# A change to a kernel

A Trainium2 kernel in raw Bass. Each change is traced through the code before it is run; then its result is given, and at the end why.

## The inputs

From the reference program:

~~~python
kernel_name = 'mk_adaln_d1_jaxref_r8_998096'
_drawn_inputs = setup_inputs
def setup_inputs(seed: int=0):
    np.random.seed(seed)
    _w = jnp.asarray
    def _L0_attn_setup():
        import jax, jax.numpy as jnp
        import numpy as np
        D_MODEL = 128
        NUM_HEADS = 16
        D_K = D_MODEL // NUM_HEADS
        ROPE_THETA = 10000.0
        def _apply_rope(t):
            S, dk = (t.shape[-2], t.shape[-1])
            inv_freq = 1.0 / ROPE_THETA ** (jnp.arange(0, dk, 2) / dk)
            angles = jnp.outer(jnp.arange(S), inv_freq)
            cos = jnp.repeat(jnp.cos(angles), 2, axis=-1).astype(t.dtype)
            sin = jnp.repeat(jnp.sin(angles), 2, axis=-1).astype(t.dtype)
            t_even = t[..., 0::2]
            t_odd = t[..., 1::2]
            t_rot = jnp.stack([-t_odd, t_even], axis=-1).reshape(t.shape)
            return t * cos + t_rot * sin
        key = jax.random.key(seed)
        kx, kq, kk, kv, ko = jax.random.split(key, 5)
        B, S = (4, 256)
        std = (2.0 / (D_MODEL + D_MODEL)) ** 0.5
        def w(k):
            return jax.random.truncated_normal(k, -3.0, 3.0, (D_MODEL, D_MODEL), jnp.float32) * std
        return {'x': jax.random.normal(kx, (B, S, D_MODEL), jnp.float32), 'Wq': w(kq), 'Wk': w(kk), 'Wv': w(kv), 'Wo': w(ko)}
    _L0_attn_in = _L0_attn_setup()
    def _L0_ffn_setup():
        import jax, jax.numpy as jnp
        import numpy as np
        import math
        N_EXP = 8
        TOP_K = 2
        CAPACITY_FACTOR = 1.25
        def _capacity(num_tokens):
            cap = math.floor(TOP_K * CAPACITY_FACTOR * num_tokens / N_EXP)
            cap += cap % 2
            return int(cap)
        key = jax.random.key(seed)
        k1, k2, k3, k4 = jax.random.split(key, 4)
        B, C, d = (4, 128, 128)
        x = jax.random.normal(k1, (B, C, d), dtype=jnp.float32)
        w_g = jax.random.normal(k2, (d, N_EXP), dtype=jnp.float32) * 0.02
        c_fc = jax.random.normal(k3, (N_EXP, d, 4 * d), dtype=jnp.float32) * 0.02
        c_proj = jax.random.normal(k4, (N_EXP, 4 * d, d), dtype=jnp.float32) * 0.02
        return {'x': x, 'w_g': w_g, 'c_fc': c_fc, 'c_proj': c_proj}
    _L0_ffn_in = _L0_ffn_setup()
    _L0_c = _w((lambda *s: np.random.randn(*s).astype(np.float32) * 0.05)(1, 128))
    _L0_wmod = _w((lambda *s: np.random.randn(*s).astype(np.float32) * 0.05)(128, 6 * 128) * 128 ** (-0.5))
    _d = {'L0_attn_x': _L0_attn_in['x'], 'L0_attn_Wq': _L0_attn_in['Wq'], 'L0_attn_Wk': _L0_attn_in['Wk'], 'L0_attn_Wv': _L0_attn_in['Wv'], 'L0_attn_Wo': _L0_attn_in['Wo'], 'L0_ffn_w_g': _L0_ffn_in['w_g'], 'L0_ffn_c_fc': _L0_ffn_in['c_fc'], 'L0_ffn_c_proj': _L0_ffn_in['c_proj'], 'L0_c': _L0_c, 'L0_wmod': _L0_wmod}
    _x0 = _d['L0_attn_x']
    _d['L0_attn_x'] = jax.random.normal(jax.random.fold_in(jax.random.key(seed), 1), (1, 2048, 128), dtype=_x0.dtype)
    del _x0
    return _d
def setup_inputs(seed=0):
    import zlib
    import numpy as np
    out = dict(_drawn_inputs(seed))
    spreads = {}
    factors = {'L0_attn_Wq': 2.929,
     'L0_attn_Wk': 2.835,
     'L0_ffn_w_g': 6.83,
     'L0_ffn_c_fc': 6.067,
     'L0_ffn_c_proj': 5.962}
    for name, (base, spread) in spreads.items():
        noise = np.random.default_rng([zlib.crc32(name.encode()), seed]).standard_normal(out[name].shape)
        drawn = base * np.exp(spread * noise) if base else spread * noise
        out[name] = jnp.asarray(drawn.astype(out[name].dtype))
    for name, factor in factors.items():
        out[name] = (out[name] * factor).astype(out[name].dtype)
    return out
~~~

## The kernel

This version passes the check below. Parts that the changes do not touch are left out, as marked.

~~~python
import numpy as np
import concourse.bass as bass
from concourse import mybir
from contextlib import ExitStack
P = 128
S = 2048
D = 128
H = 16
DK = D // H
NT = S // P
QB = 512
NB = S // QB
TB = QB // P
GH = 4
NG = H // GH
NPAIR = H // 2
E = 8
TOPK = 2
F = 4 * D
NF = F // P
CAP = 2 * int(1.25 * S) // E
CT = CAP // P
NSLOT = E * CAP
ROW = D + 2
NOWHERE = 1e6
SCALE = float(DK) ** -0.5
EPS = 1e-5
TERMS = [(0, 1), (0, 2), (0, 0), (1, 0), (2, 0), (1, 1)]
ROWS = DK * len(TERMS)
KROWS = ROWS + 3
DW = 2
AW = 3
PR = 16
D_KIND = ("mod", "q", "k", "max", "norm", "wo", "logit", "rank")
A_KIND = ("xt", "v", "negmax", "ot", "h2t", "score")
QW = 256
NC = S // QW
UT = QW // P
NU = NC * NG
MB = 4
def units():
    return [(c, g) for c in range(NC) for g in range(NG)]
def max_pieces(u):
    c, _ = units()[u]
    pieces = []
    for i in range(UT * c, UT * (c + 1)):
        b = i // TB
        pieces += [((a,), i, k0, QB) for k0 in range(0, QB * b, QB) for a in range(GH // 2)]
        keys = P * (i + 1) - QB * b
        if 2 * keys <= QB:
            pieces.append(((0, 1), i, QB * b, keys))
        else:
            pieces += [((a,), i, QB * b, keys) for a in range(GH // 2)]
    return pieces
def on_diagonal(u, kp):
    return kp == units()[u][0]
def key_columns(u, kp):
    return [(0, 0, QW), (QW, P, QW)] if on_diagonal(u, kp) else [(0, 0, QW), (QW, 0, QW)]
def score_columns(u, kp):
    at, lo, hi = key_columns(u, kp)[1]
    return at + hi - lo
BATCHES = [(TB * b, TB) for b in range(NB - 1)] + [(TB * (NB - 1), UT), (TB * (NB - 1) + UT, UT)]
BATCH_AFTER = {2 * b + 1: b for b in range(NB - 1)} | {NC - 2: NB - 1, NC - 1: NB}
ROUTES = [(0, TB * (NB - 1))] + BATCHES[NB - 1:]
LN_TILES = [slice(0, TB), slice(TB, 2 * TB), slice(2 * TB, NT)]
MAXR = ROUTES[0][1]
def epilogue(b):
    steps = [("norm", b, t) for t in range(0, BATCHES[b][1], 2)] + [("ot", b), ("wo", b), ("h2", b), ("h2t", b)]
    return steps + (routing(b - NB + 2) if b >= NB - 2 else [])
def routing(r):
    return [("logit", r), ("rank", r)] + [("scatter", r, m) for m in range(TOPK * ROUTES[r][1])]
def projections(b):
    steps = [("xn", b), ("xt", b), ("q", b), ("k", b)]
    if b >= 2:
        steps += [("split", b, n) for n in range(12)]
    return steps + [("v", b)]
LAUNCH_AT = {2: 4, 3: 12}
class Planner:
    ROW, COL, FULL = "row", "col", "full"
    SWITCH, DRAIN, SEEN = 0.1, 0.165, 0.095
    EXTRA = {"xt": (0.44, 0.65), "q": (1.72, 1.2), "k": (1.72, 1.2), "v": (0.86, 0.5), "norm": (0.88, 1.0),
             "ot": (0.44, 0.5), "wo": (0.86, 2.7), "h2t": (0.44, 0.65), "logit": (1.0, 5.0), "rank": (0.6, 6.0),
             "negmax": (0.12, 0.3)}
    def __init__(self):
# ... lines 85 to 87 left out
        self.pe = self.dve = self.act = self.pool = 0.0
        self.mode = self.ROW
        self.d_free, self.a_free = [0.0] * DW, [0.0] * AW
        self.nd = self.na = 0
# ... lines 92 to 96 left out
    def switch(self, mode):
        return self.SWITCH if mode != self.mode else 0.0
    def issue(self, mode, at, busy):
        self.mode = mode
        self.pe = at + busy
        return self.pe + self.DRAIN + self.SEEN
    def d_start(self, mode, ready=0.0):
        return max(self.pe + self.switch(mode), self.d_free[self.nd % DW], ready)
    def a_start(self, banks, mode, ready=0.0):
        return max([self.pe + self.switch(mode), ready] + [self.a_free[(self.na + n) % AW] for n in range(banks)])
    def d_use(self, seen, pace, last):
        start = max(self.dve, seen)
        self.dve = start + pace
        self.d_free[self.nd % DW] = start + last + 0.06
        self.nd += 1
    def a_use(self, seen, pace, last):
        start = max(self.act, seen)
        self.act = start + pace
        self.a_free[self.na % AW] = start + last + 0.06
        self.na += 1
        return start + last
    def piece(self, u, n, at):
        pairs, i, k0, keys = max_pieces(u)[n]
        masked = k0 + keys == P * (i + 1)
        columns = len(pairs) * keys
        seen = self.issue(self.ROW, at, columns / 2400 + 0.004 * len(pairs) + 0.112 * masked * len(pairs))
        self.d_use(seen, 0.064 + columns / 480, 0.155 + columns / 480)
        self.plan.append(("max", u, n))
        if n == len(max_pieces(u)) - 1:
            self.plan.append(("maxend", u))
            self.dve += 0.3
            self.pool = max(self.pool, self.dve + 0.1) + 1.5
            self.chains.append([self.pool + 0.1, [("negmax", u)]])
    def scores(self, u, kt, a, at):
        wide = score_columns(u, kt)
        seen = self.issue(self.ROW, at, wide / 2400 + 0.008 + 0.224 * on_diagonal(u, kt))
        for half in range(2):
            self.exp_end.append(self.a_use(seen, 0.05 + wide / 1200, 0.17 + wide / 1200) + 0.06)
        self.plan.append(("score", u, kt, a))
    def av_time(self, part):
        u, kt, n = part
        _, lo, hi = key_columns(u, kt)[n]
        return (hi - lo) / 600 - 0.02
# ... lines 140 to 153 left out
    def chain_start(self, chain):
        step = chain[1][0]
        if step[0] == "logit" and any(s[0] == "scatter" and s[1] < step[1] for c in self.chains for s in c[1]):
            return float("inf")
        if step[0] in D_KIND:
            return self.d_start(self.FULL, chain[0])
        if step[0] in A_KIND:
            return self.a_start(1, self.FULL, chain[0])
        return max(self.pe, chain[0])
# ... lines 163 to 186 left out
        chain[0] = end
        if not chain[1]:
            self.chains.remove(chain)
    def run(self):
# ... lines 191 to 193 left out
        while pieces or scores:
# ... lines 195 to 197 left out
            never = float("inf")
            at_max = self.d_start(self.ROW) if pieces else never
            if pieces and pieces[0][1] == 0 and pieces[0][0] % (2 * NG) == 0 and pieces[0][0] >= 4 * NG:
                at_max = max(at_max, self.rows_in.get(pieces[0][0] // (2 * NG), never))
            at_score = never
            if scores:
                u, kt, a = scores[0]
                t = len(self.exp_end)
                if u in self.score_ready and (t < PR or len(self.av_end) > (t - PR + 1) // GH):
                    at_score = self.a_start(2, self.ROW, self.score_ready[u])
                    if t >= PR:
                        at_score = max(at_score, self.av_end[(t - PR + 1) // GH] - 0.4)
            chain = min(self.chains, key=lambda c: (self.chain_start(c), c[0])) if self.chains else None
            at_chain = self.chain_start(chain) if chain else never
            at_av, end_av = never, never
            done = len(self.av_end)
            if groups and len(self.exp_end) >= GH * (done + 1):
# ... lines 215 to 217 left out
                end_av = at_av + self.av_time(groups[0]) + self.SWITCH
            soon = min(at_max, at_score, at_chain, at_av)
            if soon == never:
                raise ValueError("nothing can go on")
            if not pieces and soon > self.pe + 2 * WARM:
                self.plan.append(("warm",))
                self.issue(self.ROW, self.pe + self.switch(self.ROW), WARM)
                continue
            near = soon + NEAR
            if at_chain <= near and at_chain - chain[0] > AGE:
                self.chain_step(chain, at_chain)
            elif self.mode == self.COL and at_av <= near and groups[0][2] and end_av <= min(at_score, at_max) + JOIN:
                self.avs(groups.pop(0), at_av)
            elif at_score <= near and self.act - at_score < CALM:
# ... lines 232 to 236 left out
            elif at_score <= near:
                self.scores(*scores.pop(0), at_score)
            elif at_chain <= near and (at_chain + 0.5 < min(at_score, at_max) + LATE or at_chain + 0.5 < min(at_score, at_max) or chain[1][0][0] == "negmax"):
                self.chain_step(chain, at_chain)
            elif at_av <= near and (end_av <= at_score + LATE and end_av <= at_max + LATE_D or min(at_score, at_max) == never):
                self.avs(groups.pop(0), at_av)
            elif min(at_max, at_score, at_chain) < never and min(at_max, at_score, at_chain) <= soon + HOLD:
                if at_score <= min(at_max, at_chain):
                    self.scores(*scores.pop(0), at_score)
                elif at_max <= at_chain:
# ... lines 247 to 259 left out
        while self.chains:
            chain = min(self.chains, key=self.chain_start)
            self.chain_step(chain, self.chain_start(chain))
        return self.plan
NEAR, CALM, LATE, LATE_D, HOLD, JOIN = 0.05, 1.0, 0.3, -0.2, 0.2, -1.0
FLIGHT, AGE = 4.2, 3.0
AHEAD = 4
FLIGHT_EARLY, EARLY = 6.0, 16
WARM, WARM_FIRST = 0.22, 9
LOADS_FROM, GATES_FROM, ZEROS_FROM = 16, 23, 8
GET_AFTER = (1, 2)
# ... lines 271 to 288 left out
def block_kernel(nc, x, Wq, Wk, Wv, Wo, w_g, c_fc, c_proj, c, wmod, cos_t, sin_t, pad_t, out):
    f32, bf16, u32 = mybir.dt.float32, mybir.dt.bfloat16, mybir.dt.uint32
    ALU, ACT, AX = mybir.AluOpType, mybir.ActivationFunctionType, mybir.AxisListType
    st = Steps()
    plan, dring, aring = st.plan, st.dring, st.aring
    q_rows = nc.dram_tensor("q_rows", (H, ROWS, S), bf16)
    k_rows = nc.dram_tensor("k_rows", (H, ROWS, S), bf16)
    slots_x = nc.dram_tensor("slots_x", (NSLOT, ROW), f32)
    parts_y = nc.dram_tensor("parts_y", (TOPK * S, D), f32)
    ctx = ExitStack()
    with ctx:
        def sb(name, shape, dt=f32):
            return ctx.enter_context(nc.sbuf_tensor(name, shape, dt))
        def sem(name):
            return ctx.enter_context(nc.semaphore(name))
        X = sb("X", [P, NT, D])
        XN = sb("XN", [P, NT, ROW])
        hT = sb("hT", [P, S])
        KS = sb("KS", [P, NPAIR, S], bf16)
        QP = sb("QP", [P, NPAIR, 2, QB], bf16)
        VX = sb("VX", [P, NT, H, DK + 1])
        PRB = sb("PRB", [P, PR, QB])
        part_set = sb("part_set", [P, 2, 2, 3, QB], bf16)
        CS = sb("CS", [P, 2, S])
        W1 = CS[:, :, :].rearrange("p a s -> p (a s)").rearrange("p (e f) -> p e f", e=E)
        W2 = sb("W2", [P, E, NF, D])
        OT = sb("OT", [P, NG, QB])
        RT = sb("RT", [P, 2, 3, QB])
        wsb = sb("wsb", [P, 6, D])
        wg = sb("wg", [P, E])
        wm = W2[:, 0:2, :, :].rearrange("p e f d -> p (e f d)")[:, 0:6 * D]
        MODB = sb("MODB", [P, 2, D])
        modT = sb("modT", [P, 4])
        ccol = sb("ccol", [P, 4])
        silu_b = sb("silu_b", [P, P])
        sign = sb("sign", [P, D])
        stats = sb("stats", [P, NT, 6])
        mv = sb("mv", [P, 2, NT, 2])
        veps = sb("veps", [P, NT])
        half = sb("half", [P, NT])
        rstd = sb("rstd", [P, 2, NT])
        shift = sb("shift", [P, 2, NT])
        ident = sb("ident", [P, P])
        mask_i = sb("mask_i", [P, 2, P], bf16)
        mask_c = sb("mask_c", [P, 2, P], bf16)
        identb = mask_i[:, 0, :]
        before = sb("before", [P, P])
        ones = sb("ones", [P, P])
        mpart = sb("mpart", [P, MB, GH * UT, NB])
        mx = sb("mx", [P, MB, GH * UT])
        nm = sb("nm", [P, MB, 3, GH * UT])
        nmp = sb("nmp", [P, MB, UT, 2, 3, GH // 2], bf16)
        mrow = sb("mrow", [3 * GH, MB, QW], bf16)
        rl = sb("rl", [P, 2, H])
        LG = sb("LG", [P, MAXR, E])
        T8 = sb("T8", [P, MAXR, 8])
        I8 = sb("I8", [P, MAXR, 8], u32)
        io = sb("io", [P, E])
        idx_s, rk_s, keep_s = (sb(n, [P, TOPK * MAXR]) for n in ("idx_s", "rk_s", "keep_s"))
        OH_s, incl_s, before_s, restart = (sb(n, [P, E * TOPK * MAXR]) for n in ("OH_s", "incl_s", "before_s", "restart"))
        count = sb("count", [P, E, TOPK])
        restart_half = sb("restart_half", [P, E * TOPK * TB // 2])
        first_s = sb("first_s", [P, E * MAXR])
        taken = sb("taken", [P, MAXR])
        slot_s = sb("slot_s", [P, 3, TOPK * MAXR])
        put_at = sb("put_at", [P, 2, TOPK * MAXR], u32)
        back_to = sb("back_to", [P, E, CT], u32)
        row_id = sb("row_id", [P, TOPK, NT])
        row_u = sb("row_u", [P, TOPK, NT], u32)
        wt = sb("wt", [P, 3, MAXR])
        empty = sb("empty", [P, CT, ROW])[:, :, :]
        XK = sb("XK", [P, MAXR, ROW])
        On = sb("On", [P, TB, D])
        XK_late = RT[:, 0, :, :].rearrange("p r q -> p (r q)")[:, 0:(NT - MAXR) * ROW].rearrange("p (t d) -> p t d", d=ROW)
        OnT = sb("OnT", [P, QB])
        flat = KS[:, :, :].rearrange("p a s -> p (a s)").bitcast(f32)
        XB = flat[:, 0:2 * CT * ROW].rearrange("p (n t d) -> p n t d", n=2, t=CT)
        XBT = flat[:, 3 * CAP:5 * CAP].rearrange("p (n s) -> p n s", n=2)
        YB = flat[:, 5 * CAP:7 * CAP].rearrange("p (n t d) -> p n t d", n=2, t=CT)
        flatq = QP[:, :, :, :].rearrange("p h a s -> p (h a s)").bitcast(f32)
        flatp = PRB[:, :, :].rearrange("p a b -> p (a b)")
        HG = [half[:, 0:NF * CAP].rearrange("p (f s) -> p f s", f=NF) for half in (flatq, flatp[:, TOPK * NT * D:])]
        GY = flatp[:, 0:TOPK * NT * D].rearrange("p (k t d) -> p k t d", k=TOPK, t=NT)
        WK = ctx.enter_context(nc.psum_tensor("work", [P, 2 * DW, QB], f32))
        SC = [ctx.enter_context(nc.psum_tensor(f"score{i}", [P, QB], f32)) for i in range(3)]
        AV = ctx.enter_context(nc.psum_tensor("av", [P, QB], f32))
        mask_in = sem("mask_in")
        w_in, mod_in, ones_in, w2_in, w1_in = (
            sem(n) for n in ("w_in", "mod_in", "ones_in", "w2_in", "w1_in"))
        x_in = [sem(f"x_in{b}") for b in range(NB)]
        rope_in = [sem(f"rope_in{b}") for b in range(NB)]
        wm_in, wqk_in = sem("wm_in"), sem("wqk_in")
        first_part, first_rest = sem("first_part"), sem("first_rest")
        wg_in, zero_out, parts_zero = sem("wg_in"), sem("zero_out"), sem("parts_zero")
        qk_put = [sem(f"qk_put{b}") for b in range(NB)]
        qk_got = [sem(f"qk_got{b}") for b in range(NB)]
        qk_more = [sem(f"qk_more{b}") for b in range(NB)]
        m_got = [sem(f"m_got{i}") for i in range(MB)]
        const_ok = sem("const_ok")
        pool_step = sem("pool_step")
        dve_step = sem("dve_step")
        dve_const = sem("dve_const")
        act_silu = sem("act_silu")
        silu_ok = sem("silu_ok")
        rot_ok = sem("rot_ok")
        stats_ok, rstd_ok, xn_ok = sem("stats_ok"), sem("rstd_ok"), sem("xn_ok")
        modt_ok, modb_ok = sem("modt_ok"), sem("modb_ok")
        d_full, d_free = [sem(f"d_full{i}") for i in range(DW)], [sem(f"d_free{i}") for i in range(DW)]
        a_full, a_read = [sem(f"a_full{i}") for i in range(AW)], sem("a_read")
        roped, parts_ok = sem("roped"), sem("parts_ok")
        mx_ok, nmp_ok, mrow_ok = sem("mx_ok"), sem("nmp_ok"), sem("mrow_ok")
# ... lines 400 to 414 left out
        def wait_full(eng, step):
            if step[0] in D_KIND:
                r = dring[step]
                eng.wait_ge(d_full[r % DW], 2 * (r // DW + 1))
                return WK[:, 2 * (r % DW):2 * (r % DW) + 2, :]
            r = aring[step]
            eng.wait_ge(a_full[r % AW], r // AW + 1)
            return SC[r % AW]
        def wait_read(eng, step):
            if step[0] in D_KIND:
                eng.wait_ge(d_free[dring[step] % DW], dring[step] // DW + 1)
            else:
                eng.wait_ge(a_read, st.areads[step])
        def wait_bank(eng, r):
            kind, count = st.bank_use[r]
            eng.wait_ge(exped if kind == "exp" else a_read, count)
        def slot_free(step):
            return d_free[dring[step] % DW]
        def xk_tiles(first, nt):
            if first < MAXR:
                return XK[:, first:first + nt, :]
            return XK_late[:, first - MAXR:first - MAXR + nt, :]
        def norm_of(c):
            b = next(b for b, (first, nt) in enumerate(BATCHES) if first <= UT * c < first + nt)
            return ("norm", b, UT * c - BATCHES[b][0])
        def on_tile(b, t):
            return (BATCHES[b][0] + t) % TB
        def places(i, part):
            t = [t for t, term in enumerate(TERMS) if term[i] == part]
            step = t[1] - t[0] if len(t) > 1 else 1
            assert t == list(range(t[0], t[-1] + 1, step))
            return slice(t[0], t[-1] + 1, step), len(t)
        PUTS = 16 * 6
        def last_bank(t):
            return (AV[:, 0:D], SC[2][:, 0:D], WK[:, 0, 0:D], WK[:, 1, 0:D], WK[:, 2, 0:D])[t]
        def parts(which, b, r):
            return part_set[:, which, b % 2, r, :]
        def release(eng, s):
            eng.sem_inc(slot_free(s), 1)
# ... lines 454 to 456 left out
        def _(sp):
            x_t = x[0].rearrange("(t p) d -> p t d", p=P)
            def load_x(b):
                sp.dma_start(X[:, TB * b:TB * (b + 1), :], x_t[:, TB * b:TB * (b + 1), :]).then_inc(x_in[b], 16)
            def load_rope(b, n):
                cols = slice(QB * b, QB * (b + 1))
                sp.dma_start(CS[:, n, cols], (cos_t, sin_t)[n][:, cols]).then_inc(rope_in[b], 16)
# ... lines 464 to 484 left out
            def load_later():
                for b in range(2, NB):
                    load_rope(b, 0)
                    load_rope(b, 1)
                sp.dma_start(wg[:, :], w_g).then_inc(wg_in, 16)
            def put_rows(b):
                cols = slice(QB * b, QB * (b + 1))
                for n, (a, i) in enumerate((a, i) for a in range(3) for i in range(2)):
                    if b < 2:
                        sp.wait_ge(first_part, 6 * b + n + 1)
                    elif n == 0:
                        sp.wait_ge(parts_ok, 2 * (b - 1))
                    at, count = places(i, a)
                    sp.dma_start((q_rows, k_rows)[i].ap().rearrange("h (d t) s -> (h d) t s", d=DK)[:, at, cols],
                                 parts(i, b, a).rearrange("p (o s) -> p o s", o=1).to_broadcast([P, count, QB])
                                 ).then_inc(qk_put[b], 16)
            def get_rows(b, n):
                cols, pairs = slice(QB * b, QB * (b + 1)), slice(NPAIR // 2 * n, NPAIR // 2 * (n + 1))
                if n == 0:
                    sp.wait_ge(qk_put[b], PUTS)
                for par in range(2):
                    sp.dma_start(KS[64 * par:64 * par + ROWS, pairs, cols],
                                 k_pairs[par, :, pairs, cols]).then_inc((qk_got, qk_more)[n][b], 16)
                    if b < 2:
                        sp.dma_start(QP[64 * par:64 * par + ROWS, pairs, b, :],
                                     q_pairs[par, :, pairs, cols]).then_inc((qk_got, qk_more)[n][b], 16)
            def put_negmax(u):
                c, g = units()[u]
                sp.wait_ge(mrow_ok, u + 1)
                at = QW * (c % 2)
                for par in range(2):
                    sp.dma_start(QP[64 * par + ROWS:64 * par + KROWS, 2 * g:2 * g + 2, c // 2 % 2, at:at + QW],
                                 mrow[3 * GH // 2 * par:3 * GH // 2 * (par + 1), u % MB, :]).then_inc(m_got[u % MB], 16)
            def reload_q(b, t):
                sp.wait_ge(exped, t + 1)
                sp.wait_ge(qk_put[b], PUTS)
                for par in range(2):
                    sp.dma_start(QP[64 * par:64 * par + ROWS, :, b % 2, :],
                                 q_pairs[par, :, :, QB * b:QB * (b + 1)]).then_inc(qk_got[b], 16)
            def load_w2(n):
                two = slice(2 * n, 2 * n + 2)
                if n == 0:
                    sp.wait_ge(modb_ok, 2)
                sp.dma_start(W2[:, two, :, :], c_proj[two].rearrange("e (f p) d -> p e f d", p=P)).then_inc(w2_in, 16)
            def load_w1(n):
                two = slice(2 * n, 2 * n + 2)
                wait_read(sp, ("k", NB - 1))
                sp.dma_start(W1[:, two, :], c_fc[two].rearrange("e d f -> d e f")).then_inc(w1_in, 16)
            def fill_parts(n):
                rows = slice(n * CT * P, min((n + 1) * CT, TOPK * NT) * P)
                dst = parts_y[rows, :].rearrange("(t p) d -> p t d", p=P)
                sp.dma_start(dst, empty[:, 0:min(CT, TOPK * NT - n * CT), 0:D]).then_inc(parts_zero, 16)
            loads = [(load_w2, n) for n in range(E // 2)]
            loads += [(load_w1, n) for n in range(E // 2)] + [(fill_parts, n) for n in range(TOPK * NT // CT + 1)]
            went = 0
            reload_after = {}
            for b in range(2, NB):
                kp = 2 * (b - 1) - 1
                u = NG * (kp + 1) - 1
                last = ("score", u, kp, GH // 2 - 1)
                reload_after[max(last, ("split", b, 11), key=plan.index)] = (b, st.tile[u, kp, GH - 1])
            for s in plan:
                if s in (("rest", 0, 3), ("split", 2, 11), ("split", 3, 11)):
                    put_rows(s[1])
                    get_rows(s[1], 0)
                    get_rows(s[1], 1)
                elif s == ("rest", 1, 3):
                    put_rows(1)
                elif s[0] == "negmax":
                    put_negmax(s[1])
                    if s[1] in GET_AFTER:
                        get_rows(1, GET_AFTER.index(s[1]))
                    elif s[1] == GET_AFTER[-1] + 1:
                        load_later()
                    if s[1] >= LOADS_FROM:
                        for load, n in loads[went:went + 2]:
                            load(n)
                        went += 2
                if s in reload_after:
                    b, t = reload_after[s]
                    reload_q(b, t)
            assert went >= len(loads)
            sp.wait_ge(scattered, 16 * TOPK * NT)
            for e in range(E):
                if e >= 2:
                    sp.wait_ge(xbt_ps, e - 1)
                    sp.wait_ge(yb_ok, e - 1)
                sp.dma_start(XB[:, e % 2], slots_x[e * CAP:(e + 1) * CAP, :]
                             .rearrange("(t p) d -> p t d", p=P)).then_inc(xb_in[e % 2], 16)
            for i in range(2):
                sp.wait_ge(yb_out[i], 16 * CT * E // 2)
            parts_t = parts_y.ap().rearrange("(k t p) d -> p k t d", k=TOPK, p=P)
            for b in range(NB):
# ... lines 578 to 584 left out
            sp.wait_ge(out_done, 16 * NB)
        @block.gpsimd
        def _(pool):
            g = nc.gpsimd
            n = [0]
            def chain(ins):
                n[0] += 1
                ins.then_inc(pool_step, 1)
                pool.wait_ge(pool_step, n[0])
            g.memset(half[:, :], -0.5).then_inc(pool_step, 1)
            g.memset(ident[:, :], 0.0).then_inc(pool_step, 1)
            g.memset(identb, 0.0).then_inc(pool_step, 1)
            g.memset(mask_c[:, 0, :], 0.0).then_inc(pool_step, 1)
            n[0] = 4
            pool.wait_ge(pool_step, n[0])
            for m in (ident[:, :], identb):
                g.affine_select(out=m, in_=m, compare_op=ALU.not_equal, fill=1.0, base=0,
                                pattern=[[-1, P]], channel_multiplier=1).then_inc(pool_step, 1)
            g.affine_select(out=mask_c[:, 0, :], in_=mask_c[:, 0, :], compare_op=ALU.is_ge, fill=-1e30, base=0,
                            pattern=[[-1, P]], channel_multiplier=1).then_inc(pool_step, 1)
            n[0] += 3
            pool.wait_ge(pool_step, n[0])
            pool.sem_inc(const_ok, 1)
            def constants():
                g.memset(ones[:, :], 1.0).then_inc(pool_step, 1)
                n[0] += 1
                pool.wait_ge(pool_step, n[0])
                g.affine_select(out=before[:, :], in_=ones[:, :], compare_op=ALU.is_gt, fill=0.0, base=0,
                                pattern=[[1, P]], channel_multiplier=-1).then_inc(pool_step, 1)
                g.memset(VX[:, :, :, DK:DK + 1], 1.0).then_inc(pool_step, 1)
                n[0] += 2
                chain(g.iota(I8[:, 0, :], pattern=[[1, E]], base=0, channel_multiplier=0))
                chain(g.tensor_copy(io[:, :], I8[:, 0, :]))
                chain(g.iota(row_u[:, :, :], pattern=[[S, TOPK], [P, NT]], base=0, channel_multiplier=1))
                chain(g.tensor_copy(row_id[:, :, :], row_u[:, :, :]))
                chain(g.memset(restart_half[:, :], 1.0))
                chain(g.memset(restart_half[:, :].rearrange("p (n t) -> p n t", t=TB // 2)[:, :, 0:1], 0.0))
                chain(g.memset(restart[:, :], 1.0))
                chain(g.memset(restart[:, :].rearrange("p (n t) -> p n t", t=MAXR)[:, :, 0:1], 0.0))
                chain(g.tensor_copy(XN[:, :, D], row_id[:, 0, :]))
                pool.sem_inc(const_ok, 1)
            def rstd_of(which, tiles):
                chain(g.tensor_scalar(veps[:, tiles], mv[:, which, tiles, 1], EPS, None, ALU.add))
                chain(g.tensor_tensor(rstd[:, which, tiles], veps[:, tiles], half[:, tiles], ALU.pow))
                if which == 0 and tiles.start == 0:
                    pool.sem_inc(rstd_ok, 1)
                    return
                chain(g.tensor_tensor(shift[:, which, tiles], mv[:, which, tiles, 0], rstd[:, which, tiles], ALU.mult))
                g.tensor_scalar(shift[:, which, tiles], shift[:, which, tiles], -1.0, 1.0,
                                ALU.mult, ALU.mult).then_inc(rstd_ok, 1)
            gates = 0
            for s in plan:
                if s[0] == "ln":
                    b = s[1]
                    pool.wait_ge(stats_ok, b + 1)
                    rstd_of(0, LN_TILES[b])
                    if b == 0:
                        constants()
                elif s == ("mod", 1):
                    pool.wait_ge(modb_ok, 2)
                    for i in range(2):
                        chain(g.tensor_scalar(sign[:, :], MODB[:, i, :], 0.0, 2.0, ALU.is_ge, ALU.mult))
                        chain(g.tensor_scalar(sign[:, :], sign[:, :], -1.0, 1.0, ALU.add, ALU.mult))
                        chain(g.tensor_tensor(MODB[:, i, :], MODB[:, i, :], sign[:, :], ALU.mult))
                        chain(g.tensor_scalar(MODB[:, i, :], MODB[:, i, :], 0.25, 1.0, ALU.max, ALU.mult))
                        chain(g.tensor_tensor(MODB[:, i, :], MODB[:, i, :], sign[:, :], ALU.mult))
                    pool.wait_ge(w_in, 16 * 2)
                    g.tensor_tensor(wsb[:, 3, :], wsb[:, 3, :], MODB[:, 0, :], ALU.mult).then_inc(wo_ok, 1)
                elif s[0] == "split":
                    _, b, part = s
                    stage, i = part // 2, part % 2
                    r, d1 = RT[:, i, 2, :], RT[:, i, 0, :]
                    if stage == 0:
                        wait_read(pool, ("k" if i else "q", b))
                        if i == 0:
                            pool.wait_ge(qk_put[b - 2], PUTS)
                        chain(g.tensor_tensor(r, RT[:, i, 0, :], RT[:, i, 1, :], ALU.add))
                    elif stage in (1, 3):
                        chain(g.tensor_scalar(parts(i, b, stage // 2), (r, d1)[stage // 2], 1.0, 1.0, ALU.mult, ALU.mult))
                    elif stage in (2, 4):
                        src, dst = (r, d1) if stage == 2 else (d1, r)
                        chain(g.tensor_tensor(dst, src, parts(i, b, stage // 2 - 1), ALU.subtract))
                    else:
                        g.tensor_scalar(parts(i, b, 2), r, 1.0, 1.0, ALU.mult, ALU.mult).then_inc(parts_ok, 1)
                elif s[0] == "maxend":
                    u = s[1]
                    pool.wait_ge(mx_ok, u + 1)
                    if u >= MB:
                        pool.wait_ge(mrow_ok, u - MB + 1)
                    nm_r = [nm[:, u % MB, r, :] for r in range(3)]
                    nmp_r = [nmp[:, u % MB, :, :, r, :].rearrange("p i n a -> p a n i") for r in range(3)]
                    by_head = [x.rearrange("p (a n i) -> p a n i", n=2, i=UT) for x in nm_r]
                    chain(g.tensor_scalar(nm_r[0], mx[:, u % MB, :], -1.0, 1.0, ALU.mult, ALU.mult))
                    for r in range(2):
                        chain(g.tensor_copy(nmp_r[r], by_head[r]))
                        chain(g.tensor_tensor(by_head[r + 1], by_head[r], nmp_r[r], ALU.subtract))
                    g.tensor_copy(nmp_r[2], by_head[2]).then_inc(nmp_ok, 1)
                    if 0 <= u - ZEROS_FROM < E:
                        pool.wait_ge(dve_const, 2)
                        e = u - ZEROS_FROM
                        pool.dma_start(slots_x[e * CAP:(e + 1) * CAP, :].rearrange("(p t) d -> p t d", p=P),
                                       empty).then_inc(zero_out, 16)
                elif s[0] == "score":
                    _, u, kp, a = s
                    if u >= GATES_FROM and gates < E:
                        if gates == 0:
                            pool.wait_ge(w2_in, 16 * E // 2)
                        g.tensor_tensor(W2[:, gates], W2[:, gates],
                                        MODB[:, 1:2, :].to_broadcast([P, NF, D]), ALU.mult).then_inc(w2_ok, 1)
                        gates += 1
                elif s[0] == "h2":
                    b = s[1]
                    first, nt = BATCHES[b]
                    pool.wait_ge(stats2_ok, first + nt)
                    rstd_of(1, slice(first, first + nt))
                elif s[0] == "h2t":
                    b = s[1]
                    first, nt = BATCHES[b]
                    tiles = slice(first, first + nt)
                    own = xk_tiles(first, nt)
                    pool.wait_ge(h2_ok, b + 1)
                    g.tensor_copy(own[:, :, 0:D], XN[:, tiles, 0:D]).then_inc(xk_ok, 1)
                    g.tensor_copy(own[:, :, D], row_id[:, 1, tiles]).then_inc(xk_ok, 1)
                elif s[0] == "scatter":
                    _, b, m = s
                    first, nt = ROUTES[b]
                    if m == 0:
                        pool.wait_ge(rows_ok, b + 1)
                        pool.wait_ge(zero_out, 16 * E)
                    if b >= 1 and m == 0:
                        pool.wait_ge(scattered, 16 * (TOPK * first))
                    k, t = 1 - m // nt, m % nt
                    row = XN[:, first + t, :] if k == 0 else xk_tiles(first + t, 1)[:, 0, :]
                    g.indirect_dma_start(out=slots_x[:, :],
                                         out_offset=bass.IndirectOffsetOnAxis(
                                             ap=put_at[:, b % 2, k * nt + t:k * nt + t + 1], axis=0),
                                         in_=row, in_offset=None, bounds_check=NSLOT - 1,
                                         oob_is_err=False).then_inc(scattered, 16)
            pool.wait_ge(parts_zero, 16 * (TOPK * NT // CT + 1))
            for e in range(E):
                if e < E - 1:
                    pool.wait_ge(yb_ok, e + 1)
                for t in range(CT):
                    if e == E - 1:
                        pool.wait_ge(last_ok, t + 1)
                    g.indirect_dma_start(out=parts_y[:, :],
                                         out_offset=bass.IndirectOffsetOnAxis(ap=back_to[:, e, t:t + 1], axis=0),
                                         in_=YB[:, e % 2, t, :], in_offset=None, bounds_check=TOPK * S - 1,
                                         oob_is_err=False).then_inc(yb_out[e % 2], 16)
        @block.scalar
        def _(act):
            a = nc.scalar
            act.wait_ge(mod_in, 16)
            a.activation(ccol[:, 1:2], ccol[:, 0:1], ACT.Exp, scale=-1.0).then_inc(act_silu, 1)
            for s in plan:
                if s[0] == "xt":
                    b = s[1]
                    w = wait_full(act, s)
                    act.wait_ge(modt_ok, 4)
                    a.activation(hT[:, QB * b:QB * (b + 1)], w[:, 0:QB], ACT.Identity, bias=modT[:, 0:1],
                                 scale=modT[:, 1:2]).then_inc(a_read, 1)
                elif s[0] == "xn" and s[1] >= 1:
                    b = s[1]
                    act.wait_ge(rstd_ok, 2 if b == 1 else 3)
                    for t in range(TB * b, TB * (b + 1)):
                        a.activation(XN[:, t, 0:D], X[:, t, :], ACT.Identity, bias=shift[:, 0, t:t + 1],
                                     scale=rstd[:, 0, t:t + 1]).then_inc(xn_ok, 1)
                elif s[0] == "h2":
# ... lines 753 to 756 left out
                    for t in range(first, first + nt):
                        last = a.activation(XN[:, t, 0:D], X[:, t, :], ACT.Identity, bias=shift[:, 1, t:t + 1],
                                            scale=rstd[:, 1, t:t + 1])
                    last.then_inc(h2_ok, 1)
# ... lines 761 to 828 left out
        def _(dve):
            v = nc.vector
            n = [0]
            def chain(ins):
                n[0] += 1
                ins.then_inc(dve_step, 1)
                dve.wait_ge(dve_step, n[0])
            for s in plan:
                kind = s[0]
                if kind == "ln":
# ... lines 839 to 853 left out
                    for t in range(TB) if b == 0 else ():
                        v.tensor_scalar(XN[:, t, 0:D], X[:, t, :], mv[:, 0, t, 0:1], rstd[:, 0, t:t + 1],
                                        ALU.subtract, ALU.mult).then_inc(xn_ok, 1)
                    if b == 0:
# ... lines 858 to 860 left out
                        chain(v.tensor_tensor(ccol[:, 1:2], ccol[:, 0:1], ccol[:, 3:4], ALU.mult))
                        v.tensor_copy(silu_b[:, :], ccol[:, 1:2].to_broadcast([P, P])).then_inc(silu_ok, 1)
                        dve.wait_ge(wqk_in, 16 * 2)
                        for i in range(2):
                            src = wsb[:, i, :].rearrange("p (n two) -> p n two", two=2)
                            dst = wsb[:, 4 + i, :].rearrange("p (n two) -> p n two", two=2)
                            v.tensor_scalar(dst[:, :, 0], src[:, :, 1], -1.0, None, ALU.mult).then_inc(rot_ok, 1)
                            v.tensor_copy(dst[:, :, 1], src[:, :, 0]).then_inc(rot_ok, 1)
                elif kind == "mod":
                    w = wait_full(dve, s)[:, 0, :]
# ... lines 871 to 896 left out
                elif kind == "rest":
                    _, b, m = s
                    r, i = m // 2, m % 2
                    src, dst = RT[:, i, (2, 0)[r], :], RT[:, i, (0, 2)[r], :]
                    dve.wait_ge(first_part, 6 * b + m + 1)
                    v.tensor_tensor(dst, src, parts(i, b, r), ALU.subtract).then_inc(first_rest, 1)
                    if s == ("rest", 0, 3):
                        v.memset(AV[:, :], 0.0).then_inc(dve_const, 1)
                    elif s == ("rest", 1, 3):
                        chain(v.memset(empty, 0.0))
                        v.memset(empty[:, :, D:D + 1], NOWHERE).then_inc(dve_const, 1)
                elif kind == "max":
                    _, u, m = s
# ... lines 910 to 926 left out
                elif kind == "norm":
# ... lines 928 to 934 left out
                    v.tensor_tensor(On[:, at:at + 2, :].rearrange("p n (h d) -> p n h d", h=H), strips[:, :, :, 0:DK],
                                    rl[:, :, :].rearrange("p n (h o) -> p n h o", o=1).to_broadcast([P, 2, H, DK]),
                                    ALU.mult).then_inc(slot_free(s), 1)
                elif kind == "wo":
# ... lines 939 to 951 left out
                elif kind == "logit":
# ... lines 953 to 969 left out
                    v.tensor_tensor(OH_s[:, 0:E * TOPK * nt].rearrange("p (e n) -> p e n", e=E),
                                    idx.rearrange("p (o n) -> p o n", o=1).to_broadcast([P, E, TOPK * nt]),
                                    io[:, :].rearrange("p (e o) -> p e o", o=1).to_broadcast([P, E, TOPK * nt]),
                                    ALU.is_equal).then_inc(oh_ok, 1)
                elif kind == "rank":
                    b = s[1]
                    first_tile, nt = ROUTES[b]
                    tiles = slice(first_tile, first_tile + nt)
                    own = xk_tiles(first_tile, nt)
                    w = wait_full(dve, s)[:, 0, :]
                    flat_n = E * TOPK * nt
# ... lines 981 to 990 left out
                    if b >= 1:
                        chain(v.tensor_tensor(incl, incl, count[:, :, :].rearrange("p e (k o) -> p e k o", o=1)
                                              .to_broadcast([P, E, TOPK, nt]), ALU.add))
                    v.tensor_copy(count[:, :, :], incl[:, :, :, nt - 1]).then_inc(dve_step, 1)
                    v.tensor_tensor(earlier, fl, total, ALU.subtract).then_inc(dve_step, 1)
# ... lines 996 to 1000 left out
                    v.tensor_reduce(rk_s[:, 0:TOPK * nt], earlier.rearrange("p (e n) -> p n e", e=E), AX.X,
                                    ALU.add).then_inc(dve_step, 1)
                    v.tensor_tensor(first, choice[:, :, 1, :], count[:, :, 0:1].to_broadcast([P, E, nt]),
                                    ALU.mult).then_inc(dve_step, 1)
                    n[0] += 2
# ... lines 1006 to 1029 left out
                    chain(v.tensor_scalar(wt[:, 2, 0:nt], wt[:, 1, 0:nt], 1.0, None, ALU.add))
                    chain(v.reciprocal(XN[:, tiles, D + 1], wt[:, 2, 0:nt]))
                    chain(v.tensor_tensor(own[:, :, D + 1], XN[:, tiles, D + 1], wt[:, 1, 0:nt], ALU.mult))
                    dve.sem_inc(rows_ok, 1)
            for e in range(E + 1):
# ... lines 1035 to 1046 left out
                if e == E:
                    dve.wait_ge(yb_out[(E - 1) % 2], 16 * CT * ((E - 1) // 2))
                    for t in range(CT):
                        dve.wait_ge(last_ps, t + 1)
                        v.tensor_tensor(YB[:, (E - 1) % 2, t, :], last_bank(t),
                                        XB[:, (E - 1) % 2, t, D + 1:D + 2].to_broadcast([P, D]),
                                        ALU.mult).then_inc(last_ok, 1)
                elif e >= 1:
                    f = e - 1
                    dve.wait_ge(down_ps, f + 1)
                    if f >= 2:
                        dve.wait_ge(yb_out[f % 2], 16 * CT * (f // 2))
                    v.tensor_tensor(YB[:, f % 2, 0:4, :], AV[:, :].rearrange("p (t d) -> p t d", t=4),
                                    XB[:, f % 2, 0:4, D + 1:D + 2].to_broadcast([P, 4, D]), ALU.mult).then_inc(dve_step, 1)
                    v.tensor_tensor(YB[:, f % 2, 4, :], SC[2][:, 0:D],
                                    XB[:, f % 2, 4, D + 1:D + 2].to_broadcast([P, D]), ALU.mult).then_inc(dve_step, 1)
                    n[0] += 2
                    dve.wait_ge(dve_step, n[0])
# ... lines 1065 to 1071 left out
        def _(pe):
            t_ = nc.tensor
            def take(step):
                r = dring[step]
                if r >= DW:
                    pe.wait_ge(d_free[r % DW], r // DW)
                return WK[:, 2 * (r % DW):2 * (r % DW) + 2, :], d_full[r % DW]
            def take_bank(step, n=0):
                r = aring[step] + n
                if r >= AW:
                    wait_bank(pe, r - AW)
                return SC[r % AW], a_full[r % AW]
            def warm(r):
                if r >= DW:
                    pe.wait_ge(d_free[r % DW], r // DW)
                t_.matmul(WK[:, 2 * (r % DW), :], parts(0, 2, 0)[0:ROWS, 0:P], parts(0, 2, 0)[0:ROWS, :], start=True, stop=True)
            pe.wait_ge(const_ok, 1)
            used = 0
            for s in plan:
# ... lines 1091 to 1108 left out
                elif kind == "xt":
# ... lines 1110 to 1112 left out
                    for t in range(TB):
                        last = t_.transpose(w[:, t * P:(t + 1) * P], XN[:, TB * b + t, 0:D], ident[:, :])
                    last.then_inc(ok, 1)
                elif kind in ("q", "k"):
# ... lines 1117 to 1238 left out
                elif kind == "h2t":
# ... lines 1240 to 1242 left out
                    for t in range(BATCHES[b][1]):
                        last = t_.transpose(w[:, t * P:(t + 1) * P], XN[:, BATCHES[b][0] + t, 0:D], ident[:, :])
                    last.then_inc(ok, 1)
                elif kind == "logit":
# ... lines 1247 to 1264 left out
            def turn(e):
                pe.wait_ge(xb_in[e % 2], 16 * (e // 2 + 1))
                if e == 0:
                    pe.wait_ge(exped, len(st.tile))
                else:
                    pe.wait_ge(xbt_ok, 2 * e)
                for t in range(CT):
                    dst = SC[0][:, t * P:(t + 1) * P] if t < 4 else SC[1][:, 0:P]
                    last = t_.transpose(dst, XB[:, e % 2, t, 0:D], ident[:, :])
                last.then_inc(xbt_ps, 1)
            for r in range(len(dring) - DW, len(dring)):
# ... lines 1276 to 1280 left out
            pe.wait_ge(evaced, NU)
            pe.wait_ge(scattered, 16 * TOPK * NT)
            for _ in range(WARM_FIRST):
                warm(used)
            turn(0)
            for e in range(E):
# ... lines 1287 to 1299 left out
                if e >= 1:
                    pe.wait_ge(yb_ok, e)
                for t in range(CT):
                    dst = AV[:, t * D:(t + 1) * D] if t < 4 else SC[2][:, 0:D]
                    if e == E - 1:
                        dst = last_bank(t)
                    for f in range(NF):
                        last = t_.matmul(dst, HG[e % 2][:, f, t * P:(t + 1) * P], W2[:, e, f, :],
                                         start=(f == 0), stop=(f == NF - 1))
                    if e == E - 1:
# ... lines 1310 to 1312 left out
_INS = ["L0_attn_x", "L0_attn_Wq", "L0_attn_Wk", "L0_attn_Wv", "L0_attn_Wo", "L0_ffn_w_g", "L0_ffn_c_fc",
        "L0_ffn_c_proj", "L0_c", "L0_wmod"]
def rotary_tables():
    inv = (1.0 / np.float32(10000.0) ** (np.arange(0, DK, 2, dtype=np.float32) / np.float32(DK))).astype(np.float32)
    ang = np.outer(np.arange(S, dtype=np.float32), inv).astype(np.float32)
    cos, sin = (np.repeat(f(ang).astype(np.float32), 2, axis=-1).T for f in (np.cos, np.sin))
    return np.ascontiguousarray(np.tile(cos, (H, 1))), np.ascontiguousarray(np.tile(sin, (H, 1)))
def kernel(**inputs):
# ... lines 1321 to 1332 left out
    for name, a in arrays.items():
        args.append(nc.dram_tensor(name, a.shape, _mybir.dt.from_np(a.dtype), kind="ExternalInput").ap())
    args.append(nc.dram_tensor("out_dram", (1, S, D), _mybir.dt.float32, kind="ExternalOutput").ap())
# ... lines 1336 to 1339 left out
~~~

## The check

Each version is built for the chip and then run in the instruction-level simulator with its race detector on. The run must end, and the outputs must be finite and agree with the reference within bounds. A version can fail by a data race, a semaphore race, a deadlock, NaN or inf, wrong values, a read of memory that it has not written, or a refusal by the build. The simulator fills memory that was never written with NaN and refuses most reads of bytes that still belong to an earlier tile.

## Change 1, to the kernel above

~~~diff
--- before.py
+++ after.py
@@ -21,7 +21,7 @@
 CAP = 2 * int(1.25 * S) // E
 CT = CAP // P
 NSLOT = E * CAP
-ROW = D + 2
+ROW = D + 16
 NOWHERE = 1e6
 SCALE = float(DK) ** -0.5
 EPS = 1e-5
@@ -356,7 +356,7 @@
         row_id = sb("row_id", [P, TOPK, NT])
         row_u = sb("row_u", [P, TOPK, NT], u32)
         wt = sb("wt", [P, 3, MAXR])
-        empty = sb("empty", [P, CT, ROW])[:, :, :]
+        empty = sb("empty", [P, 1, ROW])[:, :, :]
         XK = sb("XK", [P, MAXR, ROW])
         On = sb("On", [P, TB, D])
         XK_late = RT[:, 0, :, :].rearrange("p r q -> p (r q)")[:, 0:(NT - MAXR) * ROW].rearrange("p (t d) -> p t d", d=ROW)
@@ -533,7 +533,7 @@
             def fill_parts(n):
                 rows = slice(n * CT * P, min((n + 1) * CT, TOPK * NT) * P)
                 dst = parts_y[rows, :].rearrange("(t p) d -> p t d", p=P)
-                sp.dma_start(dst, empty[:, 0:min(CT, TOPK * NT - n * CT), 0:D]).then_inc(parts_zero, 16)
+                sp.dma_start(dst, empty[:, :, 0:D].to_broadcast([P, min(CT, TOPK * NT - n * CT), D])).then_inc(parts_zero, 16)
             loads = [(load_w2, n) for n in range(E // 2)]
             loads += [(load_w1, n) for n in range(E // 2)] + [(fill_parts, n) for n in range(TOPK * NT // CT + 1)]
             went = 0
@@ -683,7 +683,7 @@
                         pool.wait_ge(dve_const, 2)
                         e = u - ZEROS_FROM
                         pool.dma_start(slots_x[e * CAP:(e + 1) * CAP, :].rearrange("(p t) d -> p t d", p=P),
-                                       empty).then_inc(zero_out, 16)
+                                       empty.to_broadcast([P, CT, ROW])).then_inc(zero_out, 16)
                 elif s[0] == "score":
                     _, u, kp, a = s
                     if u >= GATES_FROM and gates < E:
~~~

### Trace

1. The diff, in order.
 - `ROW = D + 16`: a row goes from 130 to 144 floats in XN, XK, XK_late, XB, `empty` and DRAM `slots_x`.
 - `empty` shrinks from [P, 5, 130] to [P, 1, 144].
 - `fill_parts` reads `empty[:, :, 0:D]` broadcast over up to 5 tiles and increments parts_zero as before.
 - The zeroing of `slots_x` reads `empty` broadcast to [P, 5, 144] and increments zero_out as before.

2. Constants and space. CAP = 2*2560//8 = 640, CT = 5, NSLOT = 5120, MAXR = 12, NT = 16. Per partition XN grows by 16*14*4 = 896 B and XK by 12*14*4 = 672 B; `empty` falls from 2600 B to 576 B. The net is 456 B less, so no space question arises.

3. Do the aliased views still fit? XK_late takes 4*144 = 576 of the 3*512 = 1536 floats of RT[:, 0]. XB takes 2*5*144 = 1440 floats of `flat`, and XBT begins at 3*640 = 1920. XBT ends at 3200, where YB begins. YB ends at 4480 of 8192. No view runs into the next.

4. Does the larger XB meet live KS data? The XB loads follow `sp.wait_ge(scattered, 16 * TOPK * NT)`, that is 512, reached only after all 32 scatters, which follow the routing of every batch. The extra floats 1300 to 1439 were a gap before XBT, so no later writer meets them.

5. Are the broadcast sources legal for DMA? `empty` is [P, 1, 144]; its middle dim of 1 becomes a step of 0 with count 5. The Trainium skill's DMA page says a source may repeat, and only a repeated destination element is unsafe. The destinations name each element once. For fill_parts n = 0 the count is min(5, 32) = 5, for n = 3 it is min(5, 17) = 5, and for n = 6 it is min(5, 2) = 2. Rows 0..639, 1920..2559 and 3840..4095 match those shapes. Seven fills reach parts_zero 112, which is the awaited 16*(32//5+1). The load list holds 4+4+7 = 15 entries, taken two at a time from unit 16, so unit 23 finishes it.

6. Is `empty` written before it is read? `chain(v.memset(empty, 0.0))` covers all 144 columns and is waited for, and the memset of column D then raises dve_const to 2. The first zeroing, at u = 8, has `pool.wait_ge(dve_const, 2)`. Every slot row therefore receives 144 defined floats: eight DMAs of 640 rows, zero_out 128. The source side of the zeroing is sound.

7. Who writes columns D+2 to D+15, 130 to 143, of XN and XK? The printed writers of XN are `XN[:, t, 0:D]` on DVE and ACT, `g.tensor_copy(XN[:, :, D], ...)`, and `v.reciprocal(XN[:, tiles, D + 1], ...)`. Those of XK are `own[:, :, 0:D]`, `own[:, :, D]` and `own[:, :, D + 1]`. With ROW = 130 these filled each row; with 144 they leave 14 floats. The diff adds no memset of the tail.

8. Does anything read that tail? The scatter takes `row = XN[:, first + t, :] if k == 0 else xk_tiles(first + t, 1)[:, 0, :]`, a full 144-float row. For route 0, nt = 12: m = 0 gives k = 1, t = 0, so row XK[:, 0, 0:144]. m = 11 reads XK[:, 11, :], m = 12 gives k = 0 and XN[:, 0, :], and m = 23 reads XN[:, 11, :]. The waits rows_ok and zero_out order the known 130 columns and DRAM; neither supplies floats 130 to 143. XK is its own allocation, with no alias under another name, so its tail was never written.

9. The last routes use XK_late for k = 1. Its tail lies over RT[:, 0], which the rope steps used, so old data probably stands there. For k = 0 the tails of XN[:, 12..15] are unwritten too.

10. Would the unwritten tail spread to the output? The scatter overwrites zeroed slots with it, and XB receives it. The printed consumers take `XB[..., 0:D]` and column D+1; the slot-to-row code is partly left out. The output can therefore stay finite, but the read by the scatter has already happened.

11. Weighing. Space, views, broadcasts and semaphore counts close. The fault is certain on every schedule: the first scatter reads 14 floats per partition of XK that nothing printed writes, and NaN copied into `slots_x` follows from the same read. The forecast is a refusal for a read of unwritten memory at the first scatter; the remaining doubt is whether a plain DMA copy of such bytes is caught, since the output need not use them.

Verdict before the run: it reads memory that it has not written, or goes out of bounds (chance of passing: 20 in 100).

### Result

The version read memory that it had not written, or went out of bounds.

~~~text
RuntimeError: Attempt to read data for sbuf tensor XK (id: 64) accessed memory that's partially uninitialized
~~~

## Trying a fix

Steps 7 and 8 found it: the partially uninitialized tensor `XK` has floats 130 to 143 of its 144-float rows unwritten when the scatter reads them. The repair must fill both scattered row sources; `XN` has the same tail, and `h2t` covers `XK` and `XK_late`.

~~~diff
--- before.py
+++ after.py
@@ -623,4 +623,5 @@
                 chain(g.memset(restart[:, :].rearrange("p (n t) -> p n t", t=MAXR)[:, :, 0:1], 0.0))
                 chain(g.tensor_copy(XN[:, :, D], row_id[:, 0, :]))
+                chain(g.memset(XN[:, :, D + 2:ROW], 0.0))
                 pool.sem_inc(const_ok, 1)
             def rstd_of(which, tiles):
@@ -704,4 +705,5 @@
                     own = xk_tiles(first, nt)
                     pool.wait_ge(h2_ok, b + 1)
+                    chain(g.memset(own[:, :, D + 2:ROW], 0.0))
                     g.tensor_copy(own[:, :, 0:D], XN[:, tiles, 0:D]).then_inc(xk_ok, 1)
                     g.tensor_copy(own[:, :, D], row_id[:, 1, tiles]).then_inc(xk_ok, 1)
~~~

Each tail is zeroed on Pool and waited for through `pool_step` before Pool issues a scatter, and `xk_ok` keeps its two increments per batch. Both writes stay inside allocated rows and touch none of the columns 0 to 129. The new write into `XK_late` lies over `RT` but follows the same `h2_ok` wait as the copies beside it. The main risk is a left-out use of `RT` or a second fault in the later fills or `XB` loads; both look unlikely. Chance of passing: 84 in 100.

The patched version passed the check.

The run confirms that with both tails zeroed the read is accepted and the check passes; it was not run on a chip. The patch cures the fault and keeps the 144-float rows. It adds one Pool memset and its wait in `constants()`, and one of each in each `h2t`, before the copies. `XK` could instead be cleared once in `constants()`, beside `XN`, though no run tried this. No run tested the `XN` or the `XK_late` clearing alone. By the printed writers the `XN` clearing is needed, since a scatter with `k == 0` reads the whole `XN` row; whether the `XK_late` clearing is needed stays open, since that tail lies over `RT`, where earlier steps wrote.

## Why change 1 failed

The deciding rule, that a read of unwritten memory is refused, comes from the check. Before the change `ROW = D + 2` protected these lines: the three column writes filled the whole row that a scatter takes. On a chip (not run) the scatter would copy stale bytes into the row tail; the printed consumers take `XB[:, e % 2, t, 0:D]` and column D + 1, so likely only the checker objects. Some consumer lines are left out.

The trace in hindsight. The forecast was right. Steps 7 and 8 decided it. The recounts hold: 456 B net saving, 512 for `scattered`, 112 for `parts_zero`, 15 loads, `XB` ending at 1440, below 1920.

False: step 11, "NaN copied into `slots_x` follows from the same read". The read itself was refused, so no copy followed.

The result settles step 11's doubt whether the copy of such bytes is caught. The tail of `XN` that step 9 names is unwritten by the printed writers, and the patched version fills it through `g.memset(XN[:, :, D + 2:ROW], 0.0)`. Steps 9 and 10 rested partly on left-out lines, for old data under `XK_late` and for the consumers.

To carry over. When a row constant is widened for padding, list every writer by column range and every reader that takes the whole row, and check that the new columns of each source buffer are written before anything reads them, a DMA copy included, even if no later step uses them.
